# A change to a kernel

A Trainium2 kernel in raw Bass. Each change is traced through the code before it is run; then its result is given, and at the end why.

## The inputs

From the reference program:

~~~python
kernel_name = 'mk_prb_d1_jaxref_r4_805a1b'
_drawn_inputs = setup_inputs
def setup_inputs(seed: int=0):
    np.random.seed(seed)
    _w = jnp.asarray
    def _L0_attn_setup():
        import jax, jax.numpy as jnp
        import numpy as np
        E, H, W = (256, 16, 64)
        D = E // H
        def _rmsnorm(t, w):
            eps = jnp.finfo(t.dtype).eps
            return t * jax.lax.rsqrt(jnp.mean(t * t, axis=-1, keepdims=True) + eps) * w
        key = jax.random.key(seed)
        ks = jax.random.split(key, 11)
        B, T = (2, 512)
        s = 1.0 / np.sqrt(E)
        return {'x': jax.random.normal(ks[0], (B, T, E), jnp.float32), 'wq': jax.random.normal(ks[1], (E, E), jnp.float32) * s, 'bq': jnp.zeros((E,), jnp.float32), 'wk': jax.random.normal(ks[2], (E, E), jnp.float32) * s, 'bk': jnp.zeros((E,), jnp.float32), 'wv': jax.random.normal(ks[3], (E, E), jnp.float32) * s, 'bv': jnp.zeros((E,), jnp.float32), 'wo': jax.random.normal(ks[4], (E, E), jnp.float32) * s, 'bo': jnp.zeros((E,), jnp.float32), 'qn_w': jnp.ones((D,), jnp.float32), 'kn_w': jnp.ones((D,), jnp.float32)}
    _L0_attn_in = _L0_attn_setup()
    def _L0_ffn_setup():
        import jax, jax.numpy as jnp
        import numpy as np
        B, T, D, FF, E, TOP_K = (8, 512, 256, 1024, 8, 2)
        key = jax.random.key(seed)
        kx, kr, k1, k2 = jax.random.split(key, 4)
        x = jax.random.normal(kx, (B, T, D), dtype=jnp.float32)
        Wr = jax.random.normal(kr, (E, D), dtype=jnp.float32) * 0.02
        W1 = jax.random.normal(k1, (E, D, FF), dtype=jnp.float32) * 0.02
        W2 = jax.random.normal(k2, (E, FF, D), dtype=jnp.float32) * 0.02
        return {'x': x, 'Wr': Wr, 'W1': W1, 'W2': W2}
    _L0_ffn_in = _L0_ffn_setup()
    _d = {'L0_attn_x': _L0_attn_in['x'], 'L0_attn_wq': _L0_attn_in['wq'], 'L0_attn_bq': _L0_attn_in['bq'], 'L0_attn_wk': _L0_attn_in['wk'], 'L0_attn_bk': _L0_attn_in['bk'], 'L0_attn_wv': _L0_attn_in['wv'], 'L0_attn_bv': _L0_attn_in['bv'], 'L0_attn_wo': _L0_attn_in['wo'], 'L0_attn_bo': _L0_attn_in['bo'], 'L0_attn_qn_w': _L0_attn_in['qn_w'], 'L0_attn_kn_w': _L0_attn_in['kn_w'], 'L0_ffn_Wr': _L0_ffn_in['Wr'], 'L0_ffn_W1': _L0_ffn_in['W1'], 'L0_ffn_W2': _L0_ffn_in['W2']}
    _x0 = _d['L0_attn_x']
    _d['L0_attn_x'] = jax.random.normal(jax.random.fold_in(jax.random.key(seed), 1), (8, 1024, 256), dtype=_x0.dtype)
    del _x0
    return _d
def setup_inputs(seed=0):
    import zlib
    import numpy as np
    out = dict(_drawn_inputs(seed))
    spreads = {'L0_attn_bq': (0.0, 0.479),
     'L0_attn_bk': (0.0, 0.8),
     'L0_attn_bv': (0.0, 0.1),
     'L0_attn_bo': (0.0, 0.1),
     'L0_attn_qn_w': (1.0, 0.6),
     'L0_attn_kn_w': (1.0, 0.2)}
    factors = {}
    for name, (base, spread) in spreads.items():
        noise = np.random.default_rng([zlib.crc32(name.encode()), seed]).standard_normal(out[name].shape)
        drawn = base * np.exp(spread * noise) if base else spread * noise
        out[name] = jnp.asarray(drawn.astype(out[name].dtype))
    for name, factor in factors.items():
        out[name] = (out[name] * factor).astype(out[name].dtype)
    return out
~~~

## The kernel

This version passes the check below.

~~~python
import concourse.bass as bass
from concourse import mybir
from contextlib import ExitStack
P = 128
def attention_and_experts(nc, x, wq, bq, wk, bk, wv, bv, wo, bo, qn_w, kn_w, Wr, W1, W2, out):
    F32, F32R, BF16, I32 = mybir.dt.float32, mybir.dt.float32r, mybir.dt.bfloat16, mybir.dt.int32
    ALU = mybir.AluOpType
    ACT = mybir.ActivationFunctionType
    AX = mybir.AxisListType
    B, T, D = x.shape
    NE, _, FF = W1.shape
    TOPK = 2
    H, WIN = 16, 64
    DH = D // H
    N = B * T
    NT = N // P
    TB = T // P
    DC = D // P
    FCH = FF // P
    ROWS = N * TOPK
    UNIT = ROWS // NT
    US = UNIT // P
    UE = (ROWS // NE) // UNIT
    assert TB == UE and B == NE and WIN * 2 == P
    HP = 4
    NP = H // 2
    NU = HP * 2 * DC
    G4 = 4
    NG = NT // G4
    LN_EPS, RMS_EPS = 1e-5, 1.1920928955078125e-07
    NEG = -1.0e30
    xt = x.rearrange("b t d -> (b t) d").rearrange("(n p) d -> p n d", p=P)
    ot = out.rearrange("b t d -> (b t) d").rearrange("(n p) d -> p n d", p=P)
    xn_rows = nc.dram_tensor("normed_rows", [N, D], F32).ap()
    expert_out = nc.dram_tensor("expert_rows", [ROWS, D], F32).ap()
    xn_t = xn_rows.rearrange("(n p) d -> p n d", p=P)
    expert_t = expert_out.rearrange("(n p k) d -> p n k d", p=P, k=TOPK)
    W1v = W1.rearrange("e (c p) f -> p e c f", p=P)
    W2v = W2.rearrange("e (f p) d -> p e f d", p=P)
    ctx = ExitStack()
    with ctx:
        def sb(name, shape, dt=F32):
            return ctx.enter_context(nc.sbuf_tensor(name, shape, dt))
        def sem(name):
            return ctx.enter_context(nc.semaphore(name))
        xn_all = sb("xn_all", [P, NT + 2, D])
        scratch = sb("scratch", [P, 2 * NU * P + 2 * G4])
        e_sb = scratch[:, 0:NU * P].rearrange("p (u k) -> p u k", k=P)
        pT_sb = scratch[:, NU * P:2 * NU * P].rearrange("p (u k) -> p u k", k=P)
        raw = sb("raw", [P, 2, 1024])
        w1h, w1l = sb("w1h", [P, DC, FF], F32R), sb("w1l", [P, DC, FF], F32R)
        w2h, w2l = sb("w2h", [P, FCH, D], F32R), sb("w2l", [P, FCH, D], F32R)
        wqkvh, wqkvl = sb("wqkvh", [P, DC, 3 * D], F32R), sb("wqkvl", [P, DC, 3 * D], F32R)
        woh, wol = sb("woh", [P, DC, D], F32R), sb("wol", [P, DC, D], F32R)
        masks = sb("masks", [P, 2, 2, P], BF16)
        ident = sb("ident", [P, P])
        identb = sb("identb", [P, P], BF16)
        upper = sb("upper", [P, P], BF16)
        onesb = sb("onesb", [P, P], BF16)
        wrT = sb("wrT", [P, DC, NE])
        qkv_bias = sb("qkv_bias", [P, 3 * D])
        bo_b = sb("bo_b", [P, D])
        nw = sb("nw", [P, 2, DH])
        qw = sb("qw", [P, DH])
        minus_half = sb("minus_half", [P, 1])
        xs = sb("xs", [P, D])
        xTh, xTl = sb("xTh", [P, DC, P], F32R), sb("xTl", [P, DC, P], F32R)
        qkb = sb("qkb", [P, 2 * D])
        sq = sb("sq", [P, 2 * D])[:, :]
        ss = sb("ss", [P, 2 * H])
        rms = sb("rms", [P, 2 * H])
        qz = sb("qz", [P, DC, 2, 2, WIN])
        kT = sb("kT", [P, DC, WIN + P])
        odd_i = sb("odd_i", [P, 1], I32)
        owner = sb("owner", [P, 2])
        v0, v1 = sb("v0", [P, D]), sb("v1", [P, D])
        at = sb("at", [P, D])
        lT = sb("lT", [P, 4 * P])
        rlw = sb("rlw", [P, 4, HP, 2, DH])
        aTh, aTl = sb("aTh", [P, DC, P], F32R), sb("aTl", [P, DC, P], F32R)
        nmax = sb("nmax", [P, NU])
        lsum = sb("lsum", [P, NU])
        xres = sb("xres", [P, D])
        xg = sb("xg", [P, US, D])
        gTh, gTl = sb("gTh", [P, DC, UNIT], F32R), sb("gTl", [P, DC, UNIT], F32R)
        hf = sb("hf", [P, 2, 2 * UNIT])
        hh, hl = sb("hh", [P, FCH, UNIT], F32R), sb("hl", [P, FCH, UNIT], F32R)
        ysb = sb("ysb", [P, US, D])
        wr_sb = xres[0:NE, :]
        logits = hf[:, 0, :].rearrange("p (t e) -> p t e", e=NE)
        stats = sb("stats", [P, 2, G4, 6])
        mv = sb("mv", [P, 2, G4, 2])
        rstd = sb("rstd", [P, 2, G4])
        wtop = sb("wtop", [P, TOPK, NT + 2 * G4])
        pidx = sb("pidx", [P, TOPK, NT + 2 * G4], I32)
        place = sb("place", [P, TOPK, NT], I32)
        places = sb("places", [P, US], I32)
        toks = sb("toks", [P, US], I32)
        wst = sb("wst", [P, 4, TOPK, 2])
        flat = scratch[:, :]
        XIN = 4
        xin = flat[:, 0:XIN * G4 * D].rearrange("p (s n d) -> p s n d", s=XIN, d=D)
        xs4 = raw[:, 0, :].rearrange("p (n d) -> p n d", d=D)
        xT4 = raw[:, 1, :].rearrange("p (c t) -> p c t", c=DC)
        logitsT = sq[0:NE, :]
        def arr(k):
            return flat[:, k * 512:(k + 1) * 512]
        row_i = at[:, 0:P].bitcast(I32)
        row_f, mf, cf, placef = [arr(4)[:, k * P:(k + 1) * P] for k in range(4)]
        which_row = arr(5).rearrange("p (r m) -> p r m", m=P)
        which_unit = arr(6).rearrange("p (r m) -> p r m", m=P)
        place_of = place[:, :, :].rearrange("p k n -> p (k n)")
        tok_of = pidx[:, :, :].rearrange("p k n -> p (k n)")
        OUT, GT = 4, 2
        gath = flat[:, 0:OUT * GT * TOPK * D].rearrange("p (s n k d) -> p s n k d", s=OUT, k=TOPK, d=D)
        ost = raw[:, :, :].rearrange("p s (a n d) -> p (s a) n d", a=OUT // 2, d=D)
        S = ctx.enter_context(nc.psum_tensor("scores_ps", [P, HP, 512], F32))
        M = ctx.enter_context(nc.psum_tensor("attn_ps", [P, 512], F32))
        FM = ctx.enter_context(nc.psum_tensor("ffn_ps", [P, 512], F32))
        HB = ctx.enter_context(nc.psum_tensor("hidden_ps", [P, 2, 512], F32))
        names = """pool_held dve_held const_loaded weights_loaded const_made attn_hi attn_split raw_loaded0
            raw_loaded1 w_hi w_split pool_step dve_step xin_loaded0 xin_loaded1 xin_loaded2 xin_loaded3
            stats_ready rstd_ready xs4_ready xn_kept x4_ps x4T_ready logitT_ps logitT_ready logit_ps
            logit_ready wr_ps sel_ready prefix_ps perm_built perm_mm order_ready xn_written
            gap_ready gap_exp wtop_ready xs_ready xT_ps xT_ready qk_ps qk_biased sq_ready ss_ready qw_ready
            qkn_ready v_ps v_ready qkT_ps khalo_ready q_kept k_kept s_ps max_ready
            exp_done pT_ps pT_low pT_high rlw_ready l_ps l_kept pv_ps at_ready aTh_ready aT_ready o_ps acc_done xres_loaded
            xres_ready xg_loaded gT_ps gTh_ready gT_ready h_ps h_evicted h_split y_ps y_evicted y_stored
            y_free gathered0 gathered1 gathered2 gathered3 combined stored0 stored1 stored2
            stored3""".split()
        s = {n: sem(n) for n in names}
        raw_loaded = [s["raw_loaded0"], s["raw_loaded1"]]
        xin_loaded = [s[f"xin_loaded{k}"] for k in range(XIN)]
        gathered = [s[f"gathered{k}"] for k in range(OUT)]
        stored = [s[f"stored{k}"] for k in range(OUT)]
        PIECES = 4
        N_CONST = 4 + 2 + 1
        def f32(ap):
            return ap.bitcast(F32)
        def w_piece(e, k):
            if k < 2:
                return W1v[:, bass.ds(e, 1), k, :]
            return W2v[:, bass.ds(e, 1), 4 * (k - 2):4 * (k - 1), :]
        def w_part(h1, h2, k):
            if k < 2:
                return h1[:, k, :]
            return h2[:, 4 * (k - 2):4 * (k - 1), :].rearrange("p f d -> p (f d)")
        def start(engine, name, by=1):
            engine.sem_inc(s[name], by)
        block = ctx.enter_context(nc.Block())
        @block.sync
        def _(sp):
            def load(dst, src):
                sp.dma_start(dst, src).then_inc(s["const_loaded"], 16)
            for r in range(OUT):
                start(sp, f"stored{r}", 16)
            for k, w in enumerate((wq, wk, wv, wo)):
                sp.dma_start(raw[:, :, k * D:(k + 1) * D],
                             w.rearrange("(c p) n -> p c n", p=P)).then_inc(s["weights_loaded"], 16)
            for k, b in enumerate((bq, bk, bv)):
                load(qkv_bias[:, k * D:(k + 1) * D], b.rearrange("(o n) -> o n", o=1).to_broadcast([P, D]))
            load(bo_b[:, :], bo.rearrange("(o n) -> o n", o=1).to_broadcast([P, D]))
            for k, w in enumerate((qn_w, kn_w)):
                load(nw[:, k, :], w.rearrange("(o n) -> o n", o=1).to_broadcast([P, DH]))
            load(wr_sb, Wr)
            with sp.Fori(0, NG // XIN) as gx:
                for r in range(XIN):
                    sp.wait_ge(s["xs4_ready"], gx * XIN + r + 1)
                    sp.dma_start(xin[:, r], xt[:, bass.ds(gx * XIN * G4 + r * G4, G4), :]
                                 ).then_inc(xin_loaded[r], 16)
            with sp.Fori(0, NG) as g:
                sp.wait_ge(s["xn_kept"], g + 2)
                sp.dma_start(xn_t[:, bass.ds(g * G4, G4), :], xn_all[:, bass.ds(g * G4, G4), :]).then_inc(s["xn_written"], 16)
            def load_piece(e, k):
                sp.dma_start(raw[:, k % 2, :], w_piece(e, k)).then_inc(raw_loaded[k % 2], 16)
            sp.wait_ge(s["logit_ready"], NG + 1)
            load_piece(0, 0)
            load_piece(0, 1)
            for k in range(2, PIECES):
                sp.wait_ge(s["w_split"], k - 1)
                load_piece(0, k)
            with sp.Fori(0, NE) as e:
                def turn(i, last):
                    if last:
                        sp.wait_ge(s["w_split"], (e + 1) * PIECES)
                        for k in range(2):
                            load_piece((e + 1) % NE, k)
                    sp.wait_ge(s["acc_done"], i + 1)
                    sp.dma_start(xres[:, :], xt[:, bass.ds(i, 1), :]).then_inc(s["xres_loaded"], 16)
                    if last:
                        for k in range(2):
                            sp.wait_ge(s["w_split"], (e + 1) * PIECES + k + 1)
                            load_piece((e + 1) % NE, k + 2)
                with sp.Fori(0, UE - 1) as j:
                    turn(e * UE + j, False)
                turn(e * UE + (UE - 1), True)
            sp.wait_ge(s["y_stored"], 16 * US * NT)
            sp.wait_ge(s["acc_done"], NT + 1)
            with sp.Fori(0, NT // GT // OUT) as go:
                for r in range(OUT):
                    sp.wait_ge(s["combined"], go * OUT + r + 1)
                    sp.dma_start(gath[:, r], expert_t[:, bass.ds((go * OUT + r) * GT, GT), :, :]
                                 ).then_inc(gathered[r], 16)
            for r in range(OUT):
                sp.wait_ge(stored[r], 16 * (NT // GT // OUT + 1))
            sp.wait_ge(s["xg_loaded"], 16 * US * (NT + 2))
        @block.gpsimd
        def _(pool):
            steps = [0]
            def step(ins, base=0):
                steps[0] += 1
                ins.then_inc(s["pool_step"], 1)
                pool.wait_ge(s["pool_step"], base + steps[0])
            def wait(name, value):
                pool.wait_ge(s[name], value)
                pool.sem_inc(s["pool_held"], 1)
            nc.gpsimd.memset(minus_half[:, :], -0.5)
            nc.gpsimd.iota(odd_i[:, :], pattern=[[0, 1]], base=0, channel_multiplier=1)
            nc.gpsimd.iota(place[:, :, :], pattern=[[1, TOPK], [TOPK * P, NT]], base=0, channel_multiplier=TOPK)
            nc.gpsimd.iota(row_i, pattern=[[1, P]], base=0, channel_multiplier=0)
            nc.gpsimd.memset(onesb[:, :], 1.0)
            nc.gpsimd.memset(upper[:, :], 1.0)
            nc.gpsimd.memset(masks[:, :, :, :], 0.0)
            step(nc.gpsimd.memset(ident[:, :], 0.0))
            step(nc.gpsimd.affine_select(out=ident[:, :], in_=ident[:, :], pattern=[[-1, P]], base=0,
                                         compare_op=ALU.not_equal, fill=1.0, channel_multiplier=1))
            nc.gpsimd.tensor_copy(identb[:, :], ident[:, :])
            nc.gpsimd.affine_select(out=upper[:, :], in_=upper[:, :], pattern=[[1, P]], base=0,
                                    compare_op=ALU.is_gt, fill=0.0, channel_multiplier=-1)
            for h in range(2):
                m = masks[h * WIN:(h + 1) * WIN, :, :, :].rearrange("p j a c -> p (j a) c")
                step(nc.gpsimd.affine_select(out=m, in_=m, pattern=[[0, 4], [1, P]], base=0,
                                             compare_op=ALU.is_gt, fill=NEG, channel_multiplier=-1))
                step(nc.gpsimd.affine_select(out=m, in_=m, pattern=[[0, 4], [-1, P]], base=WIN,
                                             compare_op=ALU.is_ge, fill=NEG, channel_multiplier=1))
                m0 = masks[h * WIN:(h + 1) * WIN, 0, 0, :]
                step(nc.gpsimd.affine_select(out=m0, in_=m0, pattern=[[1, P]], base=-WIN,
                                             compare_op=ALU.is_ge, fill=NEG, channel_multiplier=0))
            nc.gpsimd.memset(xn_all[:, NT:, :], 0.0).then_inc(s["const_made"], 1)
            base0 = steps[0]
            with pool.Fori(0, NG // 2) as g2:
                for r in range(2):
                    g = g2 * 2 + r
                    wait("stats_ready", g + 1)
                    steps[0] = 0
                    step(nc.gpsimd.tensor_scalar(rstd[:, r, :], mv[:, r, :, 1], LN_EPS, None, ALU.add), base0 + g)
                    nc.gpsimd.tensor_tensor(rstd[:, r, :], rstd[:, r, :], minus_half[:, :].to_broadcast([P, G4]),
                                            ALU.pow).then_inc(s["rstd_ready"], 1)
            base0 += NG
            def stage(t):
                if not (isinstance(t, int) and t == 0):
                    wait("xT_ps", t)
                nc.gpsimd.tensor_copy(xs[:, :], xn_all[:, bass.ds(t, 1), :]).then_inc(s["xs_ready"], 1)
            def rms_norm(t, base):
                pool.wait_ge(s["qk_biased"], t + 1)
                nc.gpsimd.tensor_tensor(sq, qkb[:, :], qkb[:, :], ALU.mult).then_inc(s["sq_ready"], 1)
                wait("ss_ready", t + 1)
                step(nc.gpsimd.tensor_scalar(rms[:, :], ss[:, :], 1.0 / DH, RMS_EPS, ALU.mult, ALU.add), base)
                step(nc.gpsimd.tensor_tensor(rms[:, :], rms[:, :], minus_half[:, :].to_broadcast([P, 2 * H]),
                                             ALU.pow), base)
                pool.wait_ge(s["qw_ready"], t + 1)
                q3 = qkb[:, :].rearrange("p (h d) -> p h d", d=DH)
                nc.gpsimd.tensor_tensor(q3, q3, rms[:, :].unsqueeze(2).to_broadcast([P, 2 * H, DH]),
                                        ALU.mult).then_inc(s["qkn_ready"], 1)
            steps[0] = 0
            wait("xn_kept", NG + 1)
            stage(0)
            rms_norm(0, base0)
            base0 += 2
            def gather(t, base):
                step(nc.gpsimd.tensor_copy(toks[:, :], tok_of[:, bass.ds(t * US, US)]), base)
                pool.sem_inc(s["pool_held"], 1)
                for n in range(US):
                    nc.gpsimd.indirect_dma_start(
                        out=xg[:, n, :], out_offset=None, in_=xn_rows[:, :],
                        in_offset=bass.IndirectOffsetOnAxis(ap=toks[:, n:n + 1], axis=0)).then_inc(s["xg_loaded"], 16)
            stage(1)
            wait("order_ready", 1)
            wait("xn_written", 16 * NG)
            steps[0] = 0
            gather(0, base0)
            wait("gT_ps", 1)
            gather(1, base0)
            base0 += 2
            def turn(i, base):
                steps[0] = 0
                if not isinstance(i, int):
                    wait("y_stored", i * (16 * US))
                nc.gpsimd.tensor_copy(places[:, :], place_of[:, bass.ds(i * US, US)]).then_inc(s["y_free"], 1)
                wait("s_ps", i + 1)
                nc.gpsimd.tensor_copy(kT[:, :, 0:WIN], kT[:, :, P:P + WIN]).then_inc(s["khalo_ready"], 1)
                wait("xres_loaded", (i + 1) * 16)
                nc.gpsimd.tensor_tensor(xres[:, :], xres[:, :], bo_b[:, :], ALU.add).then_inc(s["xres_ready"], 1)
                rms_norm(i + 1, base)
                stage(i + 2)
                wait("y_free", i + 1)
                wait("y_evicted", i + 2)
                for n in range(US):
                    nc.gpsimd.indirect_dma_start(
                        out=expert_out[:, :], out_offset=bass.IndirectOffsetOnAxis(ap=places[:, n:n + 1], axis=0),
                        in_=ysb[:, n, :], in_offset=None).then_inc(s["y_stored"], 16)
                wait("gT_ps", i + 2)
                gather(i + 2, base)
            turn(0, base0)
            with pool.Fori(1, NT) as i:
                turn(i, base0 + i * 3)
        @block.scalar
        def _(act):
            def copy(dst, src, **kw):
                return nc.scalar.activation(dst, src, ACT.Copy, **kw)
            start(act, "h_evicted", 2)
            start(act, "xn_kept")
            act.wait_ge(s["weights_loaded"], 4 * 16)
            for c in range(DC):
                copy(wqkvh[:, c, :], raw[:, c, 0:3 * D])
                copy(woh[:, c, :], raw[:, c, 3 * D:4 * D]).then_inc(s["attn_hi"], 1)
            act.wait_ge(s["wr_ps"], 1)
            copy(wrT[:, :, :], M[:, 0:DC * NE].rearrange("p (c e) -> p c e", e=NE)).then_inc(s["logit_ready"], 1)
            def keep_group(g):
                act.wait_ge(s["xs4_ready"], g + XIN + 1)
                copy(xn_all[:, bass.ds(g * G4, G4), :], xs4).then_inc(s["xn_kept"], 1)
            def keep_transposed(g, r):
                act.wait_ge(s["x4_ps"], g + 2)
                copy(xT4.rearrange("p c t -> p (c t)"),
                     S[:, 2 * r:2 * r + 2, :].rearrange("p b c -> p (b c)")).then_inc(s["x4T_ready"], 1)
            def keep_logitsT(g):
                act.wait_ge(s["logitT_ps"], g + 1)
                copy(logitsT, M[0:NE, :]).then_inc(s["logitT_ready"], 1)
            def keep_logits(g):
                act.wait_ge(s["logit_ps"], g + 1)
                copy(logits[:, bass.ds(g * G4, G4), :], FM[:, :].rearrange("p (n t) -> p n t", t=P)[:, :, 0:NE]
                     ).then_inc(s["logit_ready"], 1)
            keep_group(0)
            keep_transposed(0, 0)
            keep_group(1)
            keep_logitsT(0)
            keep_transposed(1, 1)
            with act.Fori(0, NG // 2 - 1) as g2:
                for r in range(2):
                    keep_group(g2 * 2 + r + 2)
                    keep_logits(g2 * 2 + r)
                    keep_logitsT(g2 * 2 + r + 1)
                    keep_transposed(g2 * 2 + r + 2, r)
            keep_logits(NG - 2)
            keep_logitsT(NG - 1)
            keep_logits(NG - 1)
            def keep_q(t):
                act.wait_ge(s["qkT_ps"], t + 1)
                for e in range(2):
                    copy(qz[:, :, :, e, :], S[:, 0, 0:D].rearrange("p (g a w) -> p g a w", g=DC, a=2),
                         scale=owner[:, e:e + 1]).then_inc(s["q_kept"], 1)
            def rows_hi(t):
                act.wait_ge(s["gT_ps"], t + 1)
                copy(gTh[:, :, :].rearrange("p c r -> p (c r)"), HB[:, 0, :]).then_inc(s["gTh_ready"], 1)
            def weights_hi(e, k):
                act.wait_ge(raw_loaded[k % 2], (e * 2 + k // 2 + 1) * 16)
                copy(w_part(w1h, w2h, k), raw[:, k % 2, :]).then_inc(s["w_hi"], 1)
            def gelu(u, q):
                act.wait_ge(s["h_ps"], u * 4 + q + 1)
                act.wait_ge(s["h_split"], u * 4 + q + 1)
                nc.scalar.activation(hf[:, q % 2, :], HB[:, q % 2, :], ACT.Gelu)
                nc.scalar.activation(hh[:, 2 * q:2 * q + 2, :], HB[:, q % 2, :].rearrange("p (n r) -> p n r", n=2),
                                     ACT.Gelu).then_inc(s["h_evicted"], 1)
            weights_hi(0, 0)
            weights_hi(0, 1)
            act.wait_ge(s["gap_ready"], 1)
            nc.scalar.activation(arr(0)[:, 4 * NT:5 * NT], arr(0)[:, 3 * NT:4 * NT], ACT.Exp).then_inc(s["gap_exp"], 1)
            weights_hi(0, 2)
            weights_hi(0, 3)
            act.wait_ge(s["wtop_ready"], 1)
            keep_q(0)
            rows_hi(0)
            for q in range(4):
                gelu(0, q)
            with act.Fori(0, NE) as e:
                def turn(i, last):
                    if last:
                        weights_hi(e + 1, 0)
                        weights_hi(e + 1, 1)
                    rows_hi(i + 1)
                    act.wait_ge(s["max_ready"], i + 1)
                    for u in range(NU):
                        jj, ag = u // 4, u % 4
                        ex = nc.scalar.activation(e_sb[:, u, :], S[:, jj, ag * P:(ag + 1) * P], ACT.Exp,
                                                  bias=nmax[:, u:u + 1], accum_out=lsum[:, u:u + 1])
                        if u % (NU // 2) == NU // 2 - 1:
                            ex.then_inc(s["exp_done"], 1)
                    act.wait_ge(s["pT_ps"], i * 2 + 2)
                    copy(pT_sb[:, NU // 2:, :].rearrange("p u k -> p (u k)"), S[:, 2:4, :].rearrange("p b c -> p (b c)")
                         ).then_inc(s["pT_high"], 1)
                    gelu(i + 1, 0)
                    act.wait_ge(s["l_ps"], i + 1)
                    copy(lT[:, :], S[:, 0, :]).then_inc(s["l_kept"], 1)
                    gelu(i + 1, 1)
                    if last:
                        act.wait_ge(s["y_ps"], i + 1)
                        weights_hi(e + 1, 2)
                        weights_hi(e + 1, 3)
                    act.wait_ge(s["at_ready"], i + 1)
                    copy(aTh[:, :, :].rearrange("p c t -> p (c t)"), at[:, :]).then_inc(s["aTh_ready"], 1)
                    gelu(i + 1, 2)
                    keep_q(i + 1)
                    gelu(i + 1, 3)
                with act.Fori(0, UE - 1) as j:
                    turn(e * UE + j, False)
                turn(e * UE + (UE - 1), True)
            with act.Fori(0, NT // GT // OUT) as go:
                for r in range(OUT):
                    act.wait_ge(s["combined"], go * OUT + r + OUT + 1)
                    nc.scalar.dma_start(ot[:, bass.ds((go * OUT + r) * GT, GT), :], ost[:, r]).then_inc(stored[r], 16)
        @block.vector
        def _(dve):
            V = nc.vector
            steps = [0]
            def step(ins, base=0):
                steps[0] += 1
                ins.then_inc(s["dve_step"], 1)
                dve.wait_ge(s["dve_step"], base + steps[0])
            start(dve, "xs4_ready", XIN)
            start(dve, "h_split", 2)
            start(dve, "acc_done")
            start(dve, "y_evicted")
            V.memset(v1[:, :], 0.0)
            V.memset(sq, 0.0)
            V.memset(tok_of[:, P:], 0)
            V.memset(wtop[:, :, NT:], 0.0)
            V.memset(kT[:, :, :], 0.0)
            V.memset(rlw[:, :, :, :, :], 0.0)
            for c in range(DC):
                dve.wait_ge(s["attn_hi"], c + 1)
                V.tensor_tensor(wqkvl[:, c, :], raw[:, c, 0:3 * D], f32(wqkvh[:, c, :]), ALU.subtract)
                V.tensor_tensor(wol[:, c, :], raw[:, c, 3 * D:4 * D], f32(woh[:, c, :]),
                                ALU.subtract).then_inc(s["attn_split"], 1)
            dve.wait_ge(s["const_made"], 1)
            dve.wait_ge(s["const_loaded"], 16 * N_CONST)
            step(V.tensor_tensor(qw[:, :], nw[:, 0, :], nw[:, 1, :], ALU.mult))
            step(V.tensor_scalar(qw[:, :], qw[:, :], DH ** -0.5, None, ALU.mult))
            step(V.tensor_scalar(odd_i[:, :], odd_i[:, :], 4, 1, ALU.logical_shift_right, ALU.bitwise_and))
            step(V.tensor_copy(owner[:, 1:2], odd_i[:, :]))
            step(V.tensor_scalar(owner[:, 0:1], owner[:, 1:2], -1.0, 1.0, ALU.mult, ALU.add))
            def statistics(g, x, loads):
                r = x % 2
                dve.wait_ge(xin_loaded[x], loads * 16)
                for n in range(G4):
                    last = V.bn_stats(stats[:, r, n, :], xin[:, x, n, :])
                last.then_inc(s["dve_step"], 1)
                dve.wait_ge(s["dve_step"], g + (5 + 1))
                dve.sem_inc(s["dve_held"], 1)
                for n in range(G4):
                    last = V.bn_aggr(mv[:, r, n, :], stats[:, r, n, :])
                last.then_inc(s["stats_ready"], 1)
            def normalise(g, x):
                r = x % 2
                dve.wait_ge(s["rstd_ready"], g + 1)
                dve.wait_ge(s["xn_kept"], g + 1)
                dve.wait_ge(s["x4_ps"], g + 1)
                for n in range(G4):
                    last = V.tensor_scalar(xs4[:, n, :], xin[:, x, n, :], mv[:, r, n, 0:1], rstd[:, r, n:n + 1],
                                           ALU.subtract, ALU.mult)
                last.then_inc(s["xs4_ready"], 1)
            dve.wait_ge(s["attn_split"], 2)
            statistics(0, 0, 1)
            with dve.Fori(0, NG // XIN - 1) as gx:
                for x in range(XIN):
                    statistics(gx * XIN + x + 1, (x + 1) % XIN, gx + 1 + (x + 1) // XIN)
                    normalise(gx * XIN + x, x)
            for x in range(XIN):
                if x < XIN - 1:
                    statistics(NG - XIN + x + 1, x + 1, NG // XIN)
                normalise(NG - XIN + x, x)
            base = 5 + NG
            def hi_lo_x(t):
                dve.wait_ge(s["xT_ps"], t + 1)
                ps = FM[:, 0:D].rearrange("p (c k) -> p c k", k=P)
                step(V.tensor_copy(xTh[:, :, :], ps), cur[0])
                V.tensor_tensor(xTl[:, :, :], ps, f32(xTh[:, :, :]), ALU.subtract).then_inc(s["xT_ready"], 1)
            def bias_qk(t):
                dve.wait_ge(s["qk_ps"], t + 1)
                V.tensor_tensor(qkb[:, :], M[:, :], qkv_bias[:, 0:2 * D], ALU.add).then_inc(s["qk_biased"], 1)
            def square_sums(t):
                dve.wait_ge(s["sq_ready"], t + 1)
                V.tensor_reduce(ss[:, :], sq.rearrange("p (h d) -> p h d", d=DH), AX.X,
                                ALU.add).then_inc(s["ss_ready"], 1)
                q3 = qkb[:, 0:D].rearrange("p (h d) -> p h d", d=DH)
                V.tensor_tensor(q3, q3, qw[:, :].unsqueeze(1).to_broadcast([P, H, DH]), ALU.mult).then_inc(s["qw_ready"], 1)
            def keep_k(t):
                dve.wait_ge(s["qkT_ps"], t + 1)
                if not isinstance(t, int):
                    dve.wait_ge(s["khalo_ready"], t)
                V.tensor_copy(kT[:, :, WIN:WIN + P], S[:, 1, 0:D].rearrange("p (g k) -> p g k", k=P)
                              ).then_inc(s["k_kept"], 1)
            def values(t):
                bv_b = qkv_bias[:, 2 * D:3 * D]
                step(V.tensor_copy(v0[0:WIN, :], v1[WIN:P, :]), cur[0])
                dve.wait_ge(s["v_ps"], t + 1)
                V.tensor_tensor(v0[WIN:P, :], M[0:WIN, 0:D], bv_b[0:WIN, :], ALU.add)
                V.tensor_tensor(v1[:, :], M[:, 0:D], bv_b, ALU.add).then_inc(s["v_ready"], 1)
            def rows_lo(t):
                dve.wait_ge(s["gTh_ready"], t + 1)
                V.tensor_tensor(gTl[:, :, :].rearrange("p c r -> p (c r)"), HB[:, 0, :],
                                f32(gTh[:, :, :].rearrange("p c r -> p (c r)")), ALU.subtract).then_inc(s["gT_ready"], 1)
            def weights_lo(e, k):
                dve.wait_ge(s["w_hi"], e * PIECES + k + 1)
                V.tensor_tensor(w_part(w1l, w2l, k), raw[:, k % 2, :], f32(w_part(w1h, w2h, k)),
                                ALU.subtract).then_inc(s["w_split"], 1)
            def split(u, q):
                dve.wait_ge(s["h_evicted"], u * 4 + q + 3)
                V.tensor_tensor(hl[:, 2 * q:2 * q + 2, :], hf[:, q % 2, :].rearrange("p (n r) -> p n r", n=2),
                                f32(hh[:, 2 * q:2 * q + 2, :]), ALU.subtract).then_inc(s["h_split"], 1)
            steps[0] = 0
            cur = [base]
            hi_lo_x(0)
            dve.wait_ge(s["logit_ready"], NG + 1)
            dve.wait_ge(s["xn_kept"], NG + 1)
            L = logits
            rank = arr(0).rearrange("p (n e) -> p n e", e=NE)
            tmp = arr(1).rearrange("p (n e) -> p n e", e=NE)
            top = [arr(2).rearrange("p (n e) -> p n e", e=NE), arr(3).rearrange("p (n e) -> p n e", e=NE)]
            for o in range(NE):
                first = V.memset(rank[:, :, o:o + 1], float(NE - 1 - o))
            step(first, base)
            for d in range(1, NE):
                wins = tmp[:, :, 0:NE - d]
                step(V.tensor_tensor(wins, L[:, :, 0:NE - d], L[:, :, d:NE], ALU.is_ge), base)
                step(V.tensor_tensor(rank[:, :, 0:NE - d], rank[:, :, 0:NE - d], wins, ALU.subtract), base)
                step(V.tensor_tensor(rank[:, :, d:NE], rank[:, :, d:NE], wins, ALU.add), base)
                if d == 2:
                    bias_qk(0)
                if d == 5:
                    square_sums(0)
            for k in range(TOPK):
                step(V.tensor_scalar(top[k], rank, float(k), None, ALU.is_equal), base)
            sel = arr(4)[:, 0:256].bitcast(BF16).rearrange("p (e n) -> p e n", e=NE)
            V.tensor_scalar(sel.rearrange("p e n -> p n e"), rank, float(TOPK) - 0.5, None,
                            ALU.is_lt).then_inc(s["sel_ready"], 1)
            dve.wait_ge(s["prefix_ps"], 1)
            ones512 = arr(0)
            step(V.memset(ones512, 1.0), base)
            step(V.tensor_tensor_scan(arr(7), ones512, S[:, 1, :], 0.0, ALU.mult, ALU.add), base)
            step(V.tensor_tensor(arr(7), arr(7), S[:, 1, :], ALU.subtract), base)
            step(V.tensor_tensor(arr(7), arr(7), S[:, 0, :], ALU.add), base)
            pos = arr(7).rearrange("p (e n) -> p n e", e=NE)
            def choice(k, src, dst):
                step(V.tensor_tensor(tmp, top[k], src, ALU.mult), base)
                step(V.tensor_reduce(dst, tmp, AX.X, ALU.add), base)
            ptop, l0, l1, gap, gap_e, total = [arr(0)[:, NT * k:NT * (k + 1)] for k in range(6)]
            V.tensor_copy(row_f, row_i)
            V.tensor_copy(placef, place_of)
            for k in range(TOPK):
                choice(k, pos, ptop)
                step(V.tensor_copy(tok_of[:, k * NT:(k + 1) * NT], ptop), base)
            parts = [tmp.rearrange("p n e -> p (n e)")[:, k * P:(k + 1) * P].bitcast(I32) for k in range(2)]
            V.tensor_scalar(parts[0], tok_of[:, 0:P], P - 1, None, ALU.bitwise_and)
            step(V.tensor_scalar(parts[1], tok_of[:, 0:P], 7, None, ALU.logical_shift_right), base)
            V.tensor_copy(mf, parts[0])
            step(V.tensor_copy(cf, parts[1]), base)
            with dve.Fori(0, P // 4) as b:
                for r in range(4):
                    j = bass.ds(b * 4 + r, 1)
                    dve.wait_ge(s["perm_mm"], b * 4 + (r + 1))
                    V.tensor_scalar(which_row[:, r, :], row_f, mf[:, j], None, ALU.is_equal)
                    V.tensor_scalar(which_unit[:, r, :], row_f, cf[:, j], placef[:, j], ALU.is_equal,
                                    ALU.mult).then_inc(s["perm_built"], 1)
            dve.wait_ge(s["perm_mm"], 4 + P)
            step(V.tensor_copy(place_of, HB[:, 1, 0:P]), base)
            V.tensor_scalar(tok_of[:, 0:P], place_of, 1, None, ALU.logical_shift_right).then_inc(s["order_ready"], 1)
            weights_lo(0, 0)
            weights_lo(0, 1)
            choice(0, L, l0)
            choice(1, L, l1)
            V.tensor_tensor(gap, l1, l0, ALU.subtract).then_inc(s["gap_ready"], 1)
            dve.wait_ge(s["gap_exp"], 1)
            step(V.tensor_scalar(total, gap_e, 1.0, None, ALU.add), base)
            step(V.reciprocal(wtop[:, 0, 0:NT], total), base)
            V.tensor_tensor(wtop[:, 1, 0:NT], wtop[:, 0, 0:NT], gap_e, ALU.mult).then_inc(s["wtop_ready"], 1)
            weights_lo(0, 2)
            weights_lo(0, 3)
            values(0)
            keep_k(0)
            rows_lo(0)
            for q in range(4):
                split(0, q)
            hi_lo_x(1)
            base += steps[0]
            PER = 1 + 1 + 1
            with dve.Fori(0, NE) as e:
                def turn(i, last):
                    cur[0] = i * PER + base
                    steps[0] = 0
                    dve.wait_ge(s["s_ps"], i + 1)
                    V.tensor_reduce(nmax[:, :], S[:, :, :].rearrange("p j (u k) -> p (j u) k", k=P), AX.X, ALU.max,
                                    negate=True).then_inc(s["max_ready"], 1)
                    bias_qk(i + 1)
                    if last:
                        weights_lo(e + 1, 0)
                        weights_lo(e + 1, 1)
                    rows_lo(i + 1)
                    square_sums(i + 1)
                    dve.wait_ge(s["y_ps"], i + 1)
                    dve.wait_ge(s["y_free"], i + 1)
                    V.tensor_copy(ysb[:, :, :].rearrange("p n d -> p (n d)"), FM[:, :]).then_inc(s["y_evicted"], 1)
                    dve.wait_ge(s["pT_ps"], i * 2 + 1)
                    V.tensor_copy(pT_sb[:, 0:NU // 2, :].rearrange("p u k -> p (u k)"),
                                  S[:, 0:2, :].rearrange("p b c -> p (b c)")).then_inc(s["pT_low"], 1)
                    dve.wait_ge(s["exp_done"], i * 2 + 2)
                    for eo in range(2):
                        q = slice(eo * WIN, (eo + 1) * WIN)
                        V.reciprocal(rlw[q, :, :, eo, :], lsum[q, :].rearrange("p (j a) -> p a j", j=HP).unsqueeze(3).to_broadcast([WIN, 4, HP, DH])
                                     ).then_inc(s["rlw_ready"], 1)
                    split(i + 1, 0)
                    dve.wait_ge(s["pv_ps"], i + 1)
                    dve.wait_ge(s["l_kept"], i + 1)
                    step(V.tensor_tensor(lT[:, :], M[:, :], lT[:, :], ALU.mult), cur[0])
                    pv4 = lT[:, :].rearrange("p (a g e q) -> p g a e q", a=2, g=DC, e=2)
                    V.tensor_tensor(at[:, :].rearrange("p (g a q) -> p g a q", g=DC, a=2),
                                    pv4[:, :, :, 0, :], pv4[:, :, :, 1, :], ALU.add).then_inc(s["at_ready"], 1)
                    split(i + 1, 1)
                    dve.wait_ge(s["aTh_ready"], i + 1)
                    V.tensor_tensor(aTl[:, :, :].rearrange("p c t -> p (c t)"), at[:, :],
                                    f32(aTh[:, :, :].rearrange("p c t -> p (c t)")), ALU.subtract).then_inc(s["aT_ready"], 1)
                    dve.wait_ge(s["o_ps"], i + 1)
                    dve.wait_ge(s["xres_ready"], i + 1)
                    V.tensor_tensor(xn_all[:, bass.ds(i, 1), :], M[:, 0:D].unsqueeze(1), xres[:, :].unsqueeze(1),
                                    ALU.add).then_inc(s["acc_done"], 1)
                    keep_k(i + 1)
                    split(i + 1, 2)
                    values(i + 1)
                    hi_lo_x(i + 2)
                    if last:
                        weights_lo(e + 1, 2)
                        weights_lo(e + 1, 3)
                    split(i + 1, 3)
                    assert steps[0] == PER
                with dve.Fori(0, UE - 1) as j:
                    turn(e * UE + j, False)
                turn(e * UE + (UE - 1), True)
            base += PER * NT
            def stage_weights(g, r):
                V.tensor_copy(wst[:, r, :, :], wtop[:, :, bass.ds(g * GT, GT)]).then_inc(s["combined"], 1)
            for r in range(2):
                dve.wait_ge(raw_loaded[r], 16 * 2 * (NE + 1))
            for r in range(OUT):
                stage_weights(r, r)
            with dve.Fori(0, NT // GT // OUT) as go:
                for r in range(OUT):
                    g = go * OUT + r
                    dve.wait_ge(gathered[r], (go + 1) * 16)
                    dve.wait_ge(s["combined"], g + 1)
                    dve.wait_ge(stored[r], (go + 1) * 16)
                    for n in range(GT):
                        last = V.scalar_tensor_tensor(ost[:, r, n:n + 1, :], gath[:, r, n, 0:1, :], wst[:, r, 0, n:n + 1],
                                                      xn_all[:, bass.ds(g * GT + n, 1), :], ALU.mult, ALU.add)
                    last.then_inc(s["dve_step"], 1)
                    dve.wait_ge(s["dve_step"], g * 2 + (base + 1))
                    for n in range(GT):
                        last = V.scalar_tensor_tensor(ost[:, r, n, :], gath[:, r, n, 1, :], wst[:, r, 1, n:n + 1],
                                                      ost[:, r, n, :], ALU.mult, ALU.add)
                    last.then_inc(s["dve_step"], 1)
                    dve.wait_ge(s["dve_step"], g * 2 + (base + 2))
                    stage_weights(g + OUT, r)
        @block.tensor
        def _(pe):
            MM = nc.tensor.matmul
            def split_product(dst, ah, al, bh, bl, n, start=True, stop=True):
                for c in range(n):
                    for k, (a, b) in enumerate(((ah, bh), (al, bh), (ah, bl))):
                        last = MM(dst, a(c), b(c), start=(start and c == 0 and k == 0), stop=(stop and c == n - 1 and k == 2))
                return last
            start(pe, "x4_ps")
            start(pe, "perm_mm", 4)
            pe.wait_ge(s["const_made"], 1)
            pe.wait_ge(s["const_loaded"], 16 * N_CONST)
            for c in range(DC):
                last = nc.tensor.transpose(M[:, c * NE:(c + 1) * NE], wr_sb[:, c * P:(c + 1) * P], ident[0:NE, 0:NE])
            last.then_inc(s["wr_ps"], 1)
            def transpose_group(g, r):
                pe.wait_ge(s["xs4_ready"], g + XIN + 1)
                for n in range(G4):
                    for c in range(DC):
                        last = nc.tensor.transpose(S[:, 2 * r + c, n * P:(n + 1) * P],
                                                   xs4[:, n, c * P:(c + 1) * P], ident[:, :])
                last.then_inc(s["x4_ps"], 1)
            def router(g):
                pe.wait_ge(s["x4T_ready"], g + 1)
                for c in range(DC):
                    last = MM(M[0:NE, :], wrT[:, c, :], xT4[:, c, :], start=(c == 0), stop=(c == DC - 1))
                last.then_inc(s["logitT_ps"], 1)
            def back(g):
                pe.wait_ge(s["logitT_ready"], g + 1)
                pe.wait_ge(s["logit_ready"], g + 1)
                for n in range(G4):
                    last = nc.tensor.transpose(FM[:, n * P:(n + 1) * P], sq[:, n * P:(n + 1) * P], ident[:, :])
                last.then_inc(s["logit_ps"], 1)
            transpose_group(0, 0)
            transpose_group(1, 1)
            pe.wait_ge(s["logit_ready"], 1)
            router(0)
            with pe.Fori(0, NG // 2 - 1) as g2:
                for r in range(2):
                    transpose_group(g2 * 2 + r + 2, r)
                    back(g2 * 2 + r)
                    router(g2 * 2 + r + 1)
            back(NG - 2)
            router(NG - 1)
            back(NG - 1)
            def transpose_x(t):
                pe.wait_ge(s["xs_ready"], t + 1)
                for c in range(DC):
                    last = nc.tensor.transpose(FM[:, c * P:(c + 1) * P], xs[:, c * P:(c + 1) * P], ident[:, :])
                last.then_inc(s["xT_ps"], 1)
            pe.wait_ge(s["logit_ready"], NG + 1)
            def project_qk(t):
                pe.wait_ge(s["xT_ready"], t + 1)
                split_product(M[:, :], lambda c: xTh[:, c, :], lambda c: xTl[:, c, :],
                              lambda c: wqkvh[:, c, 0:2 * D], lambda c: wqkvl[:, c, 0:2 * D], DC).then_inc(s["qk_ps"], 1)
            transpose_x(0)
            pe.wait_ge(s["attn_split"], 2)
            project_qk(0)
            pe.wait_ge(s["sel_ready"], 1)
            sel = arr(4)[:, 0:256].bitcast(BF16)
            MM(S[:, 0, :], upper[:, :], sel, start=True, stop=True)
            MM(S[:, 1, :], onesb[:, :], sel, start=True, stop=True).then_inc(s["prefix_ps"], 1)
            for j in range(P):
                pe.wait_ge(s["perm_built"], j + 1)
                MM(HB[:, 1, 0:P], which_row[:, j % 4, :], which_unit[:, j % 4, :], start=(j == 0), stop=(j == P - 1)
                   ).then_inc(s["perm_mm"], 1)
            def project_v(t):
                split_product(M[:, 0:D], lambda c: xTh[:, c, :], lambda c: xTl[:, c, :],
                              lambda c: wqkvh[:, c, 2 * D:3 * D], lambda c: wqkvl[:, c, 2 * D:3 * D], DC).then_inc(s["v_ps"], 1)
            def transpose_rows(t):
                pe.wait_ge(s["xg_loaded"], (t + 1) * (16 * US))
                if not isinstance(t, int):
                    pe.wait_ge(s["h_evicted"], t * 4 + 1)
                for c in range(DC):
                    for n in range(US):
                        k = c * US + n
                        last = nc.tensor.transpose(HB[:, 0, k * P:(k + 1) * P], xg[:, n, c * P:(c + 1) * P], ident[:, :])
                last.then_inc(s["gT_ps"], 1)
            def transpose_qk(t):
                pe.wait_ge(s["qkn_ready"], t + 1)
                for n in range(2 * DC):
                    last = nc.tensor.transpose(S[:, n // DC, (n % DC) * P:(n % DC + 1) * P], qkb[:, n * P:(n + 1) * P], ident[:, :])
                last.then_inc(s["qkT_ps"], 1)
            HIDDEN = 2 * DC * 3
            def hidden_product(q, n):
                f, c, k = 2 * q + n // (DC * 3), n // 3 % DC, n % 3
                return MM(HB[:, q % 2, (f % 2) * UNIT:(f % 2 + 1) * UNIT],
                          (w1h, w1l, w1h)[k][:, c, f * P:(f + 1) * P], (gTh, gTh, gTl)[k][:, c, :],
                          start=(c == 0 and k == 0), stop=(c == DC - 1 and k == 2))
            def hidden(u, q, n0=0, n1=HIDDEN):
                if n0 == 0:
                    pe.wait_ge(s["h_evicted"], u * 4 + q + 1)
                for n in range(n0, n1):
                    last = hidden_product(q, n)
                if n1 == HIDDEN:
                    last.then_inc(s["h_ps"], 1)
            def expert(n):
                return split_product(FM[:, n * D:(n + 1) * D],
                                     lambda c: hh[:, c, n * P:(n + 1) * P], lambda c: hl[:, c, n * P:(n + 1) * P],
                                     lambda c: w2h[:, c, :], lambda c: w2l[:, c, :], FCH)
            pe.wait_ge(s["qk_biased"], 1)
            project_v(0)
            transpose_qk(0)
            transpose_rows(0)
            pe.wait_ge(s["w_split"], 2)
            pe.wait_ge(s["gT_ready"], 1)
            for q in range(4):
                hidden(0, q)
            transpose_x(1)
            with pe.Fori(0, NE) as e:
                def turn(j, last_turn):
                    i = e * UE + j
                    pe.wait_ge(s["q_kept"], (i + 1) * 2)
                    pe.wait_ge(s["k_kept"], i + 1)
                    for jj in range(HP):
                        kind = 0 if isinstance(j, int) and j == 0 else 1
                        MM(S[:, jj, :], identb[:, :], masks[:, kind, :, :].unsqueeze(2).to_broadcast([P, 2, DC, P]),
                           start=True, stop=False)
                    for a in range(2):
                        for g in range(DC):
                            for jj in range(HP):
                                ag = a * DC + g
                                rows = slice(jj * 32, jj * 32 + 32)
                                last = MM(S[:, jj, ag * P:(ag + 1) * P],
                                          qz[rows, g, a, :, :].rearrange("p e w -> p (e w)"),
                                          kT[rows, g, a * WIN:a * WIN + P], start=False, stop=(ag == 3))
                    last.then_inc(s["s_ps"], 1)
                    pe.wait_ge(s["v_ready"], i + 1)
                    project_qk(i + 1)
                    transpose_rows(i + 1)
                    pe.wait_ge(s["h_split"], i * 4 + 6)
                    pe.wait_ge(s["w_split"], e * PIECES + 4)
                    pe.wait_ge(s["y_evicted"], i + 1)
                    expert(0)
                    expert(1).then_inc(s["y_ps"], 1)
                    def transpose_exp(half):
                        pe.wait_ge(s["exp_done"], i * 2 + half + 1)
                        for u in range(half * NU // 2, (half + 1) * NU // 2):
                            last = nc.tensor.transpose(S[:, u // 4, (u % 4) * P:(u % 4 + 1) * P], e_sb[:, u, :], ident[:, :])
                        last.then_inc(s["pT_ps"], 1)
                    transpose_exp(0)
                    if last_turn:
                        pe.wait_ge(s["w_split"], (e + 1) * PIECES + 2)
                    pe.wait_ge(s["gT_ready"], i + 2)
                    hidden(i + 1, 0)
                    transpose_exp(1)
                    pe.wait_ge(s["qk_biased"], i + 2)
                    hidden(i + 1, 1)
                    pe.wait_ge(s["pT_low"], i + 1)
                    pe.wait_ge(s["rlw_ready"], (i + 1) * 2)
                    for ag in range(4):
                        last = nc.tensor.transpose(S[:, 0, ag * P:(ag + 1) * P],
                                                   rlw[:, ag, :, :, :].rearrange("p j e d -> p (j e d)"), ident[:, :])
                    last.then_inc(s["l_ps"], 1)
                    pe.wait_ge(s["pT_high"], i + 1)
                    for a in range(2):
                        for g in range(DC):
                            for jj in range(HP):
                                ag = a * DC + g
                                cols = slice(g * P + jj * 32, g * P + jj * 32 + 32)
                                last = MM(M[jj * 32:(jj + 1) * 32, ag * P:(ag + 1) * P], (v0, v1)[a][:, cols],
                                          pT_sb[:, jj * 4 + ag, :], start=True, stop=True)
                    last.then_inc(s["pv_ps"], 1)
                    hidden(i + 1, 2)
                    pe.wait_ge(s["y_evicted"], i + 2)
                    transpose_x(i + 2)
                    pe.wait_ge(s["l_kept"], i + 1)
                    transpose_qk(i + 1)
                    pe.wait_ge(s["aT_ready"], i + 1)
                    split_product(M[:, 0:D], lambda c: aTh[:, c, :], lambda c: aTl[:, c, :],
                                  lambda c: woh[:, c, :], lambda c: wol[:, c, :], DC).then_inc(s["o_ps"], 1)
                    hidden(i + 1, 3, 0, HIDDEN * 3 // 4)
                    pe.wait_ge(s["acc_done"], i + 2)
                    project_v(i + 1)
                    hidden(i + 1, 3, HIDDEN * 3 // 4, HIDDEN)
                turn(0, False)
                with pe.Fori(1, UE - 1) as j:
                    turn(j, False)
                turn(UE - 1, True)
_INS = ["L0_attn_x", "L0_attn_wq", "L0_attn_bq", "L0_attn_wk", "L0_attn_bk", "L0_attn_wv", "L0_attn_bv", "L0_attn_wo",
        "L0_attn_bo", "L0_attn_qn_w", "L0_attn_kn_w", "L0_ffn_Wr", "L0_ffn_W1", "L0_ffn_W2"]
def kernel(**inputs):
    import numpy as _np
    import concourse.bacc as _bacc
    from concourse import mybir as _mybir
    from concourse.bass_utils import run_bass_kernel_spmd as _run
    nc = _bacc.Bacc("TRN2", target_bir_lowering=False, num_devices=1)
    arrays, args = {}, []
    for name in _INS:
        a = _np.ascontiguousarray(inputs[name])
        arrays[f"in_{name}_dram"] = a
        args.append(nc.dram_tensor(f"in_{name}_dram", a.shape, _mybir.dt.from_np(a.dtype), kind="ExternalInput").ap())
    shape = tuple(inputs["L0_attn_x"].shape)
    args.append(nc.dram_tensor("out_0_dram", shape, _mybir.dt.float32, kind="ExternalOutput").ap())
    attention_and_experts(nc, *args)
    r = _run(nc, [arrays], core_ids=[0])
    return r.results[0]["out_0_dram"]
~~~

## The check

Each version is built for the chip and then run in the instruction-level simulator with its race detector on. The run must end, and the outputs must be finite and agree with the reference within bounds. A version can fail by a data race, a semaphore race, a deadlock, NaN or inf, wrong values, a read of memory that it has not written, or a refusal by the build. The simulator fills memory that was never written with NaN and refuses most reads of bytes that still belong to an earlier tile.

## Change 1, to the kernel above

~~~diff
--- before.py
+++ after.py
@@ -54,7 +54,7 @@
         woh, wol = sb("woh", [P, DC, D], F32R), sb("wol", [P, DC, D], F32R)
         masks = sb("masks", [P, 2, 2, P], BF16)
         ident = sb("ident", [P, P])
-        identb = sb("identb", [P, P], BF16)
+        twice = sb("twice", [P, 2, WIN], BF16)
         upper = sb("upper", [P, P], BF16)
         onesb = sb("onesb", [P, P], BF16)
         wrT = sb("wrT", [P, DC, NE])
@@ -224,7 +224,9 @@
             step(nc.gpsimd.memset(ident[:, :], 0.0))
             step(nc.gpsimd.affine_select(out=ident[:, :], in_=ident[:, :], pattern=[[-1, P]], base=0,
                                          compare_op=ALU.not_equal, fill=1.0, channel_multiplier=1))
-            nc.gpsimd.tensor_copy(identb[:, :], ident[:, :])
+            for h in range(2):
+                step(nc.gpsimd.tensor_copy(twice[h * WIN:(h + 1) * WIN, :, :],
+                                           ident[h * WIN:(h + 1) * WIN, h * WIN:(h + 1) * WIN].unsqueeze(1).to_broadcast([WIN, 2, WIN])))
             nc.gpsimd.affine_select(out=upper[:, :], in_=upper[:, :], pattern=[[1, P]], base=0,
                                     compare_op=ALU.is_gt, fill=0.0, channel_multiplier=-1)
             for h in range(2):
@@ -774,8 +776,9 @@
                     pe.wait_ge(s["k_kept"], i + 1)
                     for jj in range(HP):
                         kind = 0 if isinstance(j, int) and j == 0 else 1
-                        MM(S[:, jj, :], identb[:, :], masks[:, kind, :, :].unsqueeze(2).to_broadcast([P, 2, DC, P]),
-                           start=True, stop=False)
+                        rows = slice(jj % 2 * WIN, (jj % 2 + 1) * WIN)
+                        MM(S[:, jj, :], twice[rows, :, :].rearrange("p e w -> p (e w)"),
+                           masks[rows, kind, :, :].unsqueeze(2).to_broadcast([WIN, 2, DC, P]), start=True, stop=False)
                     for a in range(2):
                         for g in range(DC):
                             for jj in range(HP):
~~~

### Trace

1. Hunks in order.
 - `identb` [P, P] bf16 becomes `twice` [P, 2, WIN] bf16, 256 bytes per partition both times.
 - GpSimd: one unstepped copy becomes two stepped copies, each on 64 partitions, counted on `pool_step`.
 - TensorE: the four mask matmuls into banks `S[:, jj, :]` contract 64 rows, `rows = slice(jj % 2 * WIN, ...)`, instead of 128.

2. Name and space. The only reader of `identb` was the mask matmul, which now reads `twice`. 128*2 bytes equals 2*64*2 bytes, so nothing grows.

3. Writer of `twice`. For h=0 the source is `ident[0:64, 0:64]`; for h=1, `ident[64:128, 64:128]`. Both are 64x64 identities, repeated over dim 1 by `to_broadcast([WIN, 2, WIN])`. Source and destination share partitions, both in SBUF, fp32 to bf16, holding exact 0 and 1. Both halves are written, 128 columns each. The source comes from a stepped `affine_select`, whose `pool.wait_ge` precedes the copies.

4. Do the two extra steps upset a constant? `step` waits for `base + steps[0]`, and `base0 = steps[0]` is taken after the setup. Setup steps go from 2+6=8 to 2+2+6=10; the first loop step then waits for 10+0+1=11, the second for 12. `base0 += NG` follows from there. No other engine waits on `pool_step`. Counts agree.

5. Does TensorE see `twice`? Each copy's completion is waited for before GpSimd continues, and `const_made` is incremented later. TensorE has `pe.wait_ge(s["const_made"], 1)` before any matmul. Ordered.

6. Values. Output partition e*64+w receives the sum over 64 rows k of `twice[k, e, w] * masks[k]`, which is the mask row with local index w. Before, partition 64+w received `masks[64+w]`. Are the halves equal? The loop `for h in range(2)` applies the same three selects, with base 0, `WIN`, `-WIN` and no h in the base, to slices of 64 partitions. The channel term counts within the slice, matching the queries: `qz[rows, g, a, :, :]` is flattened as e, w, so both halves hold the same 64 query positions. Equal halves give the same mask from either choice. Products 0*NEG are zero, finite.

7. Shapes. Stationary is [64, 128], moving [64, 2, 2, 128] = 512 columns, output 128 partitions by 512 fp32, exactly one bank. Starts at partitions 0 and 64 are legal row tiles. `start=True` clears bank jj over all four quadrants and sets its bits; the score matmuls, `start=False`, add. For `kind`, turn 0 uses 0; turns 1, middle and last use 1, as before.

8. Row tiles and banks. Mask rows by jj: 0-63, 64-127, 0-63, 64-127. Score rows by jj: 0-31, 32-63, 64-95, 96-127, each into its own bank jj. For jj=0 and 3 the rows overlap. For jj=1 the mask uses 64-127 and the score 32-63; for jj=2, 0-63 and 64-95. These are disjoint row tiles writing one bank. Can they be in flight together? The Trainium skill (PSUM page) warns that different row tiles may not access one bank at the same time, with the collision measured for tiles of one tiling mode; 64-row against 32-row tiles is not that case, which does not by itself close it.

9. Follow the order. Mask 1 (bank 1, rows 64-127) is followed by mask 3 on the same rows, so mask 3 cannot stream until mask 1 has streamed. The skill's TensorE page states that matmuls start and end in program order; score jj=1 starts after mask 3 starts, hence after mask 1 has streamed. Mask 2 (bank 2, rows 0-63) is followed by score jj=0 on rows 0-31, which needs mask 2's stream over; score jj=2 starts after that. The accumulate order mask then score holds. What remains is the drain tail, and whether the checker credits this chain; the printed code holds no semaphore between the two.

10. Same-mode pairs. The four masks are concurrent only across different banks. The eight score matmuls of one a repeat a bank only with the same rows jj*32. No same-size row tiles share a bank. Other engines reach S only through `s_ps`, incremented on the last score matmul, which ends last.

11. Weighing. Values, counts, shapes and initialisation close. The riskiest access is the mask write to banks 1 and 2 from row tiles disjoint from the score tiles; in-order matmuls with mask 3 and score 0 in between close it on the machine, leaving a PSUM conflict report as the main alternative. The forecast is a pass with limited confidence.

Verdict before the run: it passes the check (chance of passing: 60 in 100).

### Result

The version passed the check.

## Why change 1 passed

A near version failed with a data race:

~~~text
RaceCondition: Serialization hazard (Pool instruction with Q7 core 0 reading SBUF partitions 64-79 then Pool instruction with Q7 core 4 reading SBUF partitions 64-79): the earlier instruction is Pool instruction #16 and engine Pool is only synchronized with Pool instructions through #14 when the current instruction issues; two Q7 cores both reading, or both writing, the same 16 SBUF partitions at the same time can corrupt data and hang the Pool engine (seen on trn2 hardware). Make the Pool engine wait for the earlier instruction's completion before it issues the current one.
Earlier instruction:
[cut]
~~~

From that version to this one:

~~~diff
--- before.py
+++ after.py
@@ -226,6 +226,6 @@
                                          compare_op=ALU.not_equal, fill=1.0, channel_multiplier=1))
             for h in range(2):
-                nc.gpsimd.tensor_copy(twice[h * WIN:(h + 1) * WIN, :, :],
-                                      ident[h * WIN:(h + 1) * WIN, h * WIN:(h + 1) * WIN].unsqueeze(1).to_broadcast([WIN, 2, WIN]))
+                step(nc.gpsimd.tensor_copy(twice[h * WIN:(h + 1) * WIN, :, :],
+                                           ident[h * WIN:(h + 1) * WIN, h * WIN:(h + 1) * WIN].unsqueeze(1).to_broadcast([WIN, 2, WIN])))
             nc.gpsimd.affine_select(out=upper[:, :], in_=upper[:, :], pattern=[[1, P]], base=0,
                                     compare_op=ALU.is_gt, fill=0.0, channel_multiplier=-1)
~~~

The easiest place to break is GpSimd's new `twice` copy for h=1. Its operands start at partition 64, so Q7 core 0 serves partitions 64-79 there. The next instruction, the `upper` `affine_select`, starts at partition 0, so core 4 serves 64-79.

The rule comes from the message: two cores both reading, or both writing, the same 16 partitions need the earlier instruction to complete first. The Trainium skill's GPSIMD page agrees that consecutive Pool instructions are no barrier between cores.

`step(nc.gpsimd.tensor_copy(twice[...` increments `pool_step` and waits for it before `upper` issues. The near version dropped only that wrapper from the two copies. Its message names core 0 and then core 4 on 64-79, with instruction #16 beyond the synchronised #14; the h=1 copy is the only Pool instruction there that reads from partition 64 with no wait on it, and the `upper` select is the next one, so they are the pair.

The kernel before the change was protected differently: `identb[:, :]` and `upper` both start at partition 0, so each core kept its partitions.

The arithmetic also holds. Both mask halves are equal, since the selects for h=0 and h=1 use the same bases, and 64 rows of `twice` reproduce them on all 128 output partitions. The simulator also accepted the mask and score row tiles in one bank; on the chip this is not run.

The trace in hindsight. The forecast was right. Step 5 came closest, noting that each copy is waited for before GpSimd continues, but no step asked what an unstepped copy would collide with, so the Q7 core hazard was never examined. Steps 4, 6 and 7 recount correctly: 8 to 10 setup steps, equal mask halves, 512 columns.

Step 10 is false in "Other engines reach S only through `s_ps`": `keep_q` and `keep_k` wait on `qkT_ps`, the `pT_sb` copies on `pT_ps`, the `lT` copy on `l_ps`.

Step 9's claim about when mask 3 may stream is an inference. Step 11 says this chain closes the access on the machine, which is more than step 9 showed, since step 9 left the drain tail open. The result settles the checker's view of banks 1 and 2, and nothing about the drain on a chip.

To carry over. When a full-height GpSimd instruction is split into partition halves, check each neighbour with another start partition: if different Q7 cores read or write the same 16 partitions, the earlier instruction's completion must be waited for.
